# A change to a kernel

A Trainium2 kernel in raw Bass. Each change is traced through the code before it is run; then its result is given, and at the end why.

## The inputs

The reference program's inputs, by name, type and shape:

~~~text
x: float32 [16, 128, 256]
ctx_512: float32 [16, 128, 128]
itok_BxS2xS_0_7: int32 [16, 128, 128]
L0_attn_Wq: float32 [256, 256]
L0_attn_bq: float32 [256]
L0_attn_Wk: float32 [256, 256]
L0_attn_bk: float32 [256]
L0_attn_Wv: float32 [256, 256]
L0_attn_bv: float32 [256]
L0_attn_Wo: float32 [256, 256]
L0_attn_bo: float32 [256]
L0_xattn_proj_in: float32 [8, 512, 256]
L0_xattn_proj_out: float32 [8, 256, 512]
L0_ffn_weight: float32 [256, 256]
~~~

## The kernel

This version passes the check below. Parts that the changes do not touch are left out, as marked.

~~~python
from contextlib import ExitStack
import concourse.bass as bass
from concourse import mybir
ALU = mybir.AluOpType
ACT = mybir.ActivationFunctionType
AX_X = mybir.AxisListType.X
F32 = mybir.dt.float32
BF16 = mybir.dt.bfloat16
F16 = mybir.dt.float16
I32 = mybir.dt.int32
P = 128
BATCH, SEQ, D = 16, 128, 256
HEADS = 16
DH = D // HEADS
TOPK = 32
EXPERTS, HIDDEN = 8, 512
CD = D // P
CH = HIDDEN // P
UB = 2
UT = UB * SEQ
UNITS = BATCH // UB
HG = P // DH
GROUPS = HEADS // HG
TILES = UB * GROUPS
QB = P // HG
BLOCKS = SEQ // QB
FREE_BLOCKS = TOPK // QB
HALF = BLOCKS // 2
STRIP = 32
STRIPS = [slice(i, i + STRIP) for i in range(0, P, STRIP)]
SH = STRIP // DH
VW = DH + 1
SCALE = DH ** -0.5
EPS = 1e-5
MASKED = -1e30
TAKEN = -3e38
ROUND = 1.5 * 2.0 ** 23
QPOS, QNEG = 7, 8
RING_STEPS = 2 * EXPERTS
STAGED = 2
RING = 6
EXPONENT = 1 << 23
def keys(j):
    return QB * (j + 1)
def pitch(half):
    return QB * (HALF * (half + 1) - 1)
def score_at(j):
    half, i = divmod(j, HALF)
    return (HI_FROM if half else 0) + pitch(half) * i
def prob_at(j):
    return 64 * j if j < HALF else 64 * HALF + P * (j - HALF)
P_COLS = prob_at(BLOCKS)
SEL_FROM = prob_at(FREE_BLOCKS)
HI_FROM = pitch(0) * (HALF - 1) + keys(HALF - 1)
S_COLS = HI_FROM + pitch(1) * (HALF - 1) + keys(BLOCKS - 1)
LO_FROM = 512 - HI_FROM
ROUNDS = TOPK // 8
STAGES = 2 * ROUNDS - 1
SEL_GROUP = (BLOCKS - FREE_BLOCKS) // 2
SEL_STEPS = 2 * STAGES
def expert_steps():
    steps = [("L1", 0, 0), ("L1", 0, 1)]
    for e in range(1, EXPERTS):
        steps += [("L1", e, 0), ("L2", e - 1, 0), ("L1", e, 1), ("L2", e - 1, 1)]
    return steps + [("L2", EXPERTS - 1, 0), ("L2", EXPERTS - 1, 1)]
SLOTS = 4 * EXPERTS
STEADY = {
# ... lines 68 to 78 left out
FIRST = STEADY | {
# ... lines 80 to 88 left out
SECOND = STEADY | {
    "shift2": -1, "copy_scores": -4.75, "select": 4.5, "pace": 0.5, "copy_probs": 8.75, "ln1_apply": 42.5,
    "h_low": -0.5, "ffn": 90.25, "ffn_scale": 90, "spread_q": -14, "copy_q4t": 87.5, "ln1_stats": 41, "keep": 6.75,
    "x1t_high": 40.75, "shift3": -2, "turn_probs": 8.25, "turn_x1": 42, "x2t_low": 79.75, "out_proj": 38.5,
    "rstd3": 98.5, "ln3_stats": 99.75, "turn_o": 37.25, "load_ctx": 46.5, "ln2_stats": 75.75, "copy_ot": 37.5,
    "turn_q4": 87.75, "normalise": 13.5, "ln3_apply": 107.25, "copy_q": -10.5, "copy_probs2": 10.25, "load_x": 19,
    "gate_scale": 46.25, "rstd1": 36.75, "copy_v": 41.75, "gate_sums": 31.75, "quantise": 82, "load_xt": -10.5,
    "gated_add": -1, "copy_k": -20.25, "to_q4": 84.75, "k": 19, "turn_probs2": 9,
}
LAST = STEADY | {
    "shift2": 0, "normalise": 11.75, "x_plus_bo": 20.25, "gate_sums": 31.5, "experts": 43.75, "copy_probs": 8.75,
    "turn_probs2": 9, "shift1": 0.25, "copy_k": -11, "ffn": 94.75, "out_proj": 38.5, "attend": 13.5, "to_q4": 87.25,
    "rstd2": 76.75, "copy_scores": -6, "ffn_residual": 78.5, "exp": 5, "ffn_scale": 88, "turn_o": 37.25,
    "turn_x2": 77.5, "copy_q4t": 89.25, "ln3_stats": 99.25, "copy_v": 32, "rstd1": 39.25, "store": 116.25,
    "ln1_apply": 41, "ln2_apply": 76.75, "quantise": 85.25, "ln2_stats": 71.5, "v": 11.75, "load_xt": -11.75,
    "gate_scale": 49.75, "x2t_high": 82.5, "spread_q": -13.5, "rstd3": 98.75, "keep": 7.75, "copy_q": -12.25,
    "ln1_stats": 37.5, "hadamard": 81.5, "k": 25, "x2t_low": 81.25, "gate_out": -0.5,
}
PREP_SLOTS = 6.0
PREP = {
    "load_w": 14.5, "w_squares": 0.75, "w_sum": 1.5, "w_scale": 2.75, "w_high": 3.75, "w1_low": 1, "w2_low": 5.25,
    "ffn_abs": -8.25, "ffn_sum": 1, "ffn_ternary": 43.5,
}
AHEAD = {
    "load_xa": 6.25, "k": -0.25, "copy_k": -0.25, "v": 0.75, "copy_v": 1.25, "at1": 10, "at2": 13.75, "at3": 17.5,
    "at4": 24.5, "at5": 43.5, "at6": 55, "at7": 117.75,
}
TILE_STEPS = (("pe", "scores"), ("act", "copy_scores"), ("act", "exp"), ("dve", "keep"), ("pe", "attend"),
              ("dve", "normalise"))
UNIT_STEPS = (
    ("sp", "load_xt"), ("pe", "q"), ("act", "copy_q"), ("pe", "k"), ("act", "copy_k"), ("pe", "v"), ("act", "copy_v"),
    ("sp", "load_ctx"), ("sp", "load_x"), ("pool", "x_plus_bo"), ("pe", "turn_o"), ("act", "copy_ot"),
    ("pe", "out_proj"), ("dve", "ln1_stats"), ("pool", "rstd1"), ("dve", "ln1_apply"), ("pe", "turn_x1"),
    ("act", "x1t_high"), ("dve", "x1t_low"), ("dve", "gate_scale"),
    ("dve", "ln2_stats"), ("pool", "rstd2"), ("dve", "ln2_apply"), ("pe", "turn_x2"), ("act", "x2t_high"),
    ("dve", "x2t_low"), ("pe", "hadamard"), ("dve", "quantise"), ("act", "to_q4"), ("pe", "turn_q4"),
    ("act", "copy_q4t"), ("pe", "ffn"), ("dve", "ffn_scale"), ("pool", "ffn_residual"), ("dve", "ln3_stats"),
    ("pool", "rstd3"), ("dve", "ln3_apply"), ("sp", "store"),
)
AHEAD_STEPS = (("sp", "load_xa"), ("pe", "k"), ("act", "copy_k"), ("pe", "v"), ("act", "copy_v"))
PREP_STEPS = (("sp", "load_w"), ("act", "w_squares"), ("pe", "w_sum"), ("dve", "w_scale"), ("act", "w_high"),
              ("pool", "w1_low"), ("pool", "w2_low"))
def build_schedule():
    placed = []
    def put(slot, engine, name, v, *args):
        placed.append((slot, (engine, name, v, args)))
    for v in range(UNITS):
        at = FIRST if v == 0 else SECOND if v == 1 else LAST if v == UNITS - 1 else STEADY
        base = SLOTS * v
        for i, (kind, e, z) in enumerate(expert_steps()):
            s = base + at["experts"] + i
            put(s, "pe", kind, v, e, z)
            if kind == "L1":
                put(s + at["relu"], "act", "relu", v, e, z)
                put(s + at["h_low"], "pool", "h_low", v, e, z)
            elif z == 1:
                put(s + at["gate_out"], "act", "gate_out", v, e)
                put(s + at["gated_add"], "pool", "gated_add", v, e)
        for k in range(TILES):
            tile = base + SLOTS // TILES * k + at[f"shift{k}"]
# ... lines 149 to 153 left out
            for half, n in enumerate(("", "2")):
                put(tile + at["turn_probs" + n], "pe", "turn_probs", v, k, half)
                put(tile + at["copy_probs" + n], "act", "copy_probs", v, k, half)
            put(base + at["spread_q"] + k, "pool", "spread_q", v, k)
        for b in range(UB):
            put(base + at["gate_sums"] + b, "dve", "gate_sums", v, b)
# ... lines 160 to 174 left out
SCHEDULE = build_schedule()
def decoder_layer(nc, x, xt, ctx_w, itok, wqt, bq, wkt, bk, wvt, bv, wot, bo, w1t, w2t, ffnt,
                  c_ident, c_hadamard, c_causal, c_heads, out):
    with ExitStack() as stack:
        def sb(name, shape, dt=F32):
            return stack.enter_context(nc.sbuf_tensor(name, shape, dt))
        def sem(name):
            return stack.enter_context(nc.semaphore(name))
        def bank(name):
            return stack.enter_context(nc.psum_tensor(name, [P, 512], F32))
# ... lines 185 to 209 left out
        kt_sb = sb("kt_sb", [P, RING, GROUPS, UT])
        q_spread = sb("q_spread", [P, TILES, BLOCKS, SH, QB])
        v_sb = sb("v_sb", [P, RING, UB * HEADS, VW])
        s_sb = sb("s_sb", [P, 2, S_COLS])
        top8 = sb("top8", [P, 2, BLOCKS, 8])
        next8 = sb("next8", [P, BLOCKS, 8])
        neg_max = sb("neg_max", [P, 2, BLOCKS])
        taken = sb("taken", [P, P_COLS])
        p_sb = sb("p_sb", [P, 2, P_COLS])
        pt_sb = sb("pt_sb", [P, 2, HG, BLOCKS, QB])
        rsum = sb("rsum", [P, HG])
        o_sb = sb("o_sb", [P, UB, D])
        ot_sb = sb("ot_sb", [P, CD, UT])
        x_sb = sb("x_sb", [P, UB, D])
        xb_sb = sb("xb_sb", [P, UB, D])
        t1 = sb("t1", [P, UB, D])
        t3 = sb("t3", [P, UB, D])
        stats = sb("stats", [P, 3, UB, 6])
        meanvar = sb("meanvar", [P, 3, UB, 2])
        var_eps = sb("var_eps", [P, 3, UB])
        rstd = sb("rstd", [P, 3, UB])
        x1 = sb("x1", [P, UB, D])
        x1t_hi, x1t_lo = sb("x1t_hi", [P, CD, UT], F16), sb("x1t_lo", [P, CD, UT], F16)
        x2 = sb("x2", [P, UB, D])
        x2t_hi, x2t_lo = sb("x2t_hi", [P, CD, UT], F16), sb("x2t_lo", [P, CD, UT], F16)
        out_sb = sb("out_sb", [P, UB, D])
        had_sb, ffn_sb = out_sb, x2
        ctx_sb = sb("ctx_sb", [P, UB, SEQ])
        itok_sb = sb("itok_sb", [P, UB, SEQ], I32)
        gate_part = sb("gate_part", [P, UB, EXPERTS, SEQ], BF16)
        gate_raw = sb("gate_raw", [P, UB, EXPERTS])
        gate = sb("gate", [P, UB, EXPERTS])
        h_raw = sb("h_raw", [P, 2, 2, UT])
        h_hi, h_lo = sb("h_hi", [P, 2, CH, UT], F16), sb("h_lo", [P, 2, CH, UT], F16)
        go_sb = sb("go_sb", [P, 2, UB, D])
        acc = sb("acc", [P, UB, D])
        amax = sb("amax", [P, UB])
        xscale = sb("xscale", [P, UB])
        xscale_inv = sb("xscale_inv", [P, UB])
        rounded = sb("rounded", [P, UB, D])
        clipped = sb("clipped", [P, UB, D])
        q4 = sb("q4", [P, UB, D], BF16)
        q4t = sb("q4t", [P, CD, UT], BF16)
        tmp_a, tmp_b = rounded, clipped
        f_sb = rounded
        ps_s = stack.enter_context(nc.psum_tensor("ps_s", [P, 1024], F32))
# ... lines 256 to 259 left out
        misc_h = ps_misc[:, :].bitcast(BF16)
        s_const, s_qk, s_vo, s_ffnw = sem("s_const"), sem("s_qk"), sem("s_vo"), sem("s_ffnw")
        w_loaded = [sem(f"w_loaded{i}") for i in range(STAGED)]
        w_squared, w_summed, w_step, w_high_ready, w1_low_step, w2_low_step, w2_low_ready, w_undo_step, had_cast = (
            sem(n) for n in ("w_squared", "w_summed", "w_step", "w_high_ready", "w1_low_step", "w2_low_step",
                             "w2_low_ready",
                             "w_undo_step", "had_cast"))
        s_xt, s_xa, s_x, s_ctx, s_store = sem("xt_loaded"), sem("xa_loaded"), sem("x_loaded"), sem("ctx_loaded"), sem("out_stored")
        zeroed, pool_const, cast_done, ffn_prep, ffn_abs, ffn_sum = (
            sem("zeroed"), sem("pool_const"), sem("cast_done"), sem("ffn_prep"), sem("ffn_abs"), sem("ffn_sum"))
        q_ready, k_ready, v_ready, s_ready, pt_ready, pv_ready = (
            sem(n) for n in ("q_ready", "k_ready", "v_ready", "s_ready", "pt_ready", "pv_ready"))
        ot_ready, y_ready, x1t_ready, l1_done, l2_done = (
            sem(n) for n in ("ot_ready", "y_ready", "x1t_ready", "l1_done", "l2_done"))
        x2t_ready, xh_ready, q4t_ready, f_ready = (
            sem(n) for n in ("x2t_ready", "xh_ready", "q4t_ready", "f_ready"))
        q_copied, k_copied, v_copied, s_copied, pt_copied, ot_copied = (
            sem(n) for n in ("q_copied", "k_copied", "v_copied", "s_copied", "pt_copied", "ot_copied"))
        x1t_high, x2t_high, q4t_copied, relu_done, e_ready, q4_ready = (
            sem(n) for n in ("x1t_high", "x2t_high", "q4t_copied", "relu_done", "e_ready", "q4_ready"))
        x1t_low, x2t_low, w1_low_ready = sem("x1t_low"), sem("x2t_low"), sem("w1_low_ready")
        max_ready, nmax_ready, sel_step, p_ready, rsum_ready, o_ready = (
            sem(n) for n in ("max_ready", "nmax_ready", "sel_step", "p_ready", "rsum_ready", "o_ready"))
        t1_ready, t3_ready, gate_summed, gate_ready, go_done, acc_done = (
            sem(n) for n in ("t1_ready", "t3_ready", "gate_summed", "gate_ready", "go_done", "acc_done"))
        x1_ready, x2_ready, out_ready = sem("x1_ready"), sem("x2_ready"), sem("out_ready")
        stat_step = [sem(f"stat_step{i}") for i in range(3)]
        dve_held, pool_held, act_held, pe_held = (
            sem("dve_held"), sem("pool_held"), sem("act_held"), sem("pe_held"))
        s_zeroed = sem("s_zeroed")
        quant_step, inv_ready, f_scaled = sem("quant_step"), sem("inv_ready"), sem("f_scaled")
        spread_ready, xb_ready, h_low_done = sem("spread_ready"), sem("xb_ready"), sem("h_low_done")
        eps_added = [sem(f"eps_added{i}") for i in range(3)]
        rstd_ready = [sem(f"rstd_ready{i}") for i in range(3)]
        MISC = {
            "q": (q_copied, 1, lambda k: 1), "k": (k_copied, 1, lambda k: 1), "v": (v_copied, 1, lambda k: 1),
            "attend": (o_ready, TILES, lambda k: k + 1), "turn_o": (ot_copied, 1, lambda k: 1),
            "out_proj": (t1_ready, 1, lambda k: 1), "turn_x1": (x1t_low, 1, lambda k: 1),
            "turn_x2": (x2t_low, 1, lambda k: 1),
            "hadamard": (quant_step, 4, lambda k: 3), "turn_q4": (q4t_copied, 1, lambda k: 1),
            "ffn": (f_scaled, 1, lambda k: 1),
        }
        def walk(engine, step, eng):
            for e, name, v, args in SCHEDULE:
                if e == engine:
                    step(name, v, *args)
        def wait(eng, s, value):
            if value > 0:
                eng.wait_ge(s, value)
        block = stack.enter_context(nc.Block())
        @block.sync
        def _(sp):
            def rows(a):
                return a.rearrange("(c p) n -> p c n", p=P)
            def load_xt(v):
                wait(sp, q_ready, v)
                if v == 1:
                    sp.wait_ge(k_ready, 1)
                    sp.wait_ge(v_ready, 1)
                sp.dma_start(xt_sb[:, :, :], rows(xt)[:, :, v * UT:(v + 1) * UT]).then_inc(s_xt, 16)
            def step(name, v, *args):
                if name == "load_xt":
                    if v > 0:
                        load_xt(v)
                elif name == "load_xa":
                    wait(sp, k_ready, v if v > 1 else 0)
                    wait(sp, v_ready, v if v > 1 else 0)
                    sp.dma_start(xa_sb[:, :, :], rows(xt)[:, :, v * UT:(v + 1) * UT]).then_inc(s_xa, 16)
                elif name == "load_x":
                    wait(sp, xb_ready, v)
                    sp.dma_start(x_sb[:, :, :], x.rearrange("b s d -> s b d")[:, v * UB:(v + 1) * UB, :])\
                        .then_inc(s_x, 16)
                elif name == "load_ctx":
                    wait(sp, gate_summed, UB * v)
                    sp.dma_start(ctx_sb[:, :, :], ctx_w.rearrange("b s k -> s b k")[:, v * UB:(v + 1) * UB, :])\
                        .then_inc(s_ctx, 16)
                    sp.dma_start(itok_sb[:, :, :], itok.rearrange("b s k -> s b k")[:, v * UB:(v + 1) * UB, :])\
                        .then_inc(s_ctx, 16)
                elif name == "load_w":
                    e, = args
                    wait(sp, w1_low_ready, e - STAGED + 1)
                    wait(sp, w2_low_ready, e - STAGED + 1)
                    sp.dma_start(w1_raw[:, e % STAGED, :, :], rows(w1t[e])).then_inc(w_loaded[e % STAGED], 16)
                    sp.dma_start(w2_raw[:, e % STAGED, :, :], rows(w2t[e])).then_inc(w_loaded[e % STAGED], 16)
                elif name == "store":
                    sp.wait_ge(out_ready, v + 1)
                    sp.dma_start(out.rearrange("b s d -> s b d")[:, v * UB:(v + 1) * UB, :], out_sb[:, :, :])\
                        .then_inc(s_store, 16)
            sp.dma_start(wq_sb[:, :, :], rows(wqt)).then_inc(s_qk, 16)
            load_xt(0)
            sp.dma_start(wk_sb[:, :, :], rows(wkt)).then_inc(s_qk, 16)
            for dst, src in ((bq_sb, bq), (bk_sb, bk), (head_mask, c_heads), (causal, c_causal), (ident, c_ident)):
                sp.dma_start(dst[:, :], src[:, :]).then_inc(s_const, 16)
            sp.dma_start(wv_sb[:, :, :], rows(wvt)).then_inc(s_vo, 16)
            sp.dma_start(ffn_sb[:, :, :], rows(ffnt)).then_inc(s_ffnw, 16)
# ... lines 355 to 359 left out
            walk("sp", step, sp)
            sp.wait_ge(s_store, 16 * (UNITS + 1))
        CONSTS = 5 * 16
        @block.gpsimd
        def _(pool):
            nc.gpsimd.memset(minus_half[:, :], -0.5)
            nc.gpsimd.memset(ones[:, :], 1.0)
            nc.gpsimd.memset(v_sb[:, :, :, DH:VW], 1.0)
            nc.gpsimd.memset(pt_sb[:, :, :, :, :], 0.0).then_inc(pool_const, 1)
            pool.wait_ge(s_const, CONSTS)
            def step(name, v, *args):
                if name == "spread_q":
                    k, = args
                    b, g = divmod(k, GROUPS)
                    pool.wait_ge(q_copied, v + 1)
                    wait(pool, s_ready, TILES * (v - 1) + k + 1)
                    q_in = qt_sb[:, g, b * SEQ:(b + 1) * SEQ].rearrange("p (j a q) -> p j a q", a=1, q=QB)
                    nc.gpsimd.tensor_tensor(
                        q_spread[:, k, :, :, :], q_in.broadcast_to([P, BLOCKS, SH, QB]),
                        head_mask[:, :].rearrange("p (a h c) -> p a h c", a=1, c=1).broadcast_to([P, BLOCKS, SH, QB]),
                        ALU.mult).then_inc(spread_ready, 1)
                elif name == "x_plus_bo":
                    pool.wait_ge(s_x, 16 * (v + 1))
                    if v == 0:
                        pool.wait_ge(s_vo, 64)
                    wait(pool, t1_ready, v)
                    for b in range(UB):
                        last = nc.gpsimd.tensor_tensor(xb_sb[:, b, :], x_sb[:, b, :], bo_sb[:, :], ALU.add)
                    last.then_inc(xb_ready, 1)
                elif name == "h_low":
                    e, z = args
                    i = RING_STEPS * v + 2 * e + z
                    pool.wait_ge(relu_done, 2 * i + 2)
                    wait(pool, l2_done, RING_STEPS * v + 2 * e - 2)
                    nc.gpsimd.tensor_tensor(h_lo[:, e % 2, 2 * z:2 * z + 2, :], h_raw[:, z, :, :],
                                            h_hi[:, e % 2, 2 * z:2 * z + 2, :], ALU.subtract)\
                        .then_inc(h_low_done, 1)
                elif name in ("w1_low", "w2_low"):
                    e, = args
                    i, raw, hi, lo, step_done, ready = (
                        (0, w1_raw, w1_hi, w1_lo, w1_low_step, w1_low_ready) if name == "w1_low" else
                        (1, w2_raw, w2_hi, w2_lo, w2_low_step, w2_low_ready))
                    pool.wait_ge(w_high_ready, 2 * e + i + 1)
                    nc.gpsimd.tensor_scalar(raw[:, e % STAGED, :, :], raw[:, e % STAGED, :, :],
                                            w_pow[:, e, i:i + 1], 1.0, ALU.mult, ALU.mult).then_inc(step_done, 1)
                    pool.wait_ge(step_done, e + 1)
                    nc.gpsimd.tensor_tensor(lo[:, e, :, :], raw[:, e % STAGED, :, :], hi[:, e, :, :],
                                            ALU.subtract).then_inc(ready, 1)
                elif name == "gated_add":
                    e, = args
                    pool.wait_ge(go_done, EXPERTS * v + e + 1)
                    prev = x1 if e == 0 else acc
                    wait(pool, acc_done, EXPERTS * v + e)
                    if e == 0:
                        wait(pool, x2_ready, v)
                    nc.gpsimd.tensor_tensor(acc[:, :, :], go_sb[:, e % 2, :, :], prev[:, :, :], ALU.add)\
                        .then_inc(acc_done, 1)
                elif name == "ffn_residual":
                    pool.wait_ge(f_scaled, v + 1)
                    wait(pool, out_ready, v)
                    nc.gpsimd.tensor_tensor(t3[:, :, :], f_sb[:, :, :], x2[:, :, :], ALU.add).then_inc(t3_ready, 1)
                elif name in ("rstd1", "rstd2", "rstd3"):
                    i = int(name[-1]) - 1
                    pool.wait_ge(stat_step[i], 2 * (v + 1))
                    pool.sem_inc(pool_held, 1)
                    nc.gpsimd.tensor_scalar(var_eps[:, i, :], meanvar[:, i, :, 1], EPS, None, ALU.add)\
                        .then_inc(eps_added[i], 1)
                    pool.wait_ge(eps_added[i], v + 1)
                    nc.gpsimd.tensor_tensor(rstd[:, i, :], var_eps[:, i, :], minus_half[:, :], ALU.pow)\
                        .then_inc(rstd_ready[i], 1)
            walk("pool", step, pool)
        @block.scalar
        def _(act):
            act.wait_ge(s_const, CONSTS)
            act.activation(ident_h[:, :], ident[:, :], ACT.Copy)
            act.activation(causal_h[:, :], causal[:, :], ACT.Copy).then_inc(cast_done, 1)
            def step(name, v, *args):
                n = TILES * v + args[0] if name in ("exp", "copy_scores", "copy_probs") else None
                if name == "copy_q":
                    act.wait_ge(q_ready, v + 1)
                    wait(act, spread_ready, TILES * v)
                    for g in range(GROUPS):
                        last = act.activation(qt_sb[:, g, :], ps_misc[:, g * UT:(g + 1) * UT], ACT.Identity,
                                              bias=bq_sb[:, g:g + 1])
                    last.then_inc(q_copied, 1)
                elif name == "copy_k":
                    act.wait_ge(k_ready, v + 1)
                    wait(act, s_ready, TILES * (v - RING + 1))
                    for g in range(GROUPS):
                        last = act.activation(kt_sb[:, v % RING, g, :], ps_misc[:, g * UT:(g + 1) * UT], ACT.Identity,
                                              bias=bk_sb[:, g:g + 1])
                    last.then_inc(k_copied, 1)
                elif name == "copy_v":
                    act.wait_ge(v_ready, v + 1)
                    wait(act, pv_ready, TILES * (v - RING + 1))
                    act.activation(v_sb[:, v % RING, :, 0:DH], ps_misc[:, :].rearrange("p (h d) -> p h d", d=DH),
                                   ACT.Copy).then_inc(v_copied, 1)
                elif name == "copy_scores":
                    k, = args
                    wait(act, p_ready, n - 1)
                    act.wait_ge(s_ready, n + 1)
                    act.activation(s_sb[:, k % 2, :], ps_s[:, LO_FROM:LO_FROM + S_COLS], ACT.Copy).then_inc(s_copied, 1)
                elif name == "exp":
                    k, = args
                    act.wait_ge(max_ready, n + 1)
                    act.sem_inc(act_held, 1)
                    act.activation(neg_max[:, k % 2, :], top8[:, k % 2, :, 0], ACT.Copy, scale=-SCALE)\
                        .then_inc(nmax_ready, 1)
                    act.wait_ge(nmax_ready, n + 1)
                    wait(act, pt_ready, 2 * n - 2)
                    if n < TILES * UNITS - 1:
                        act.wait_ge(s_copied, n + 2)
                    for j in range(BLOCKS):
                        m, at = QB * (j + 1), prob_at(j)
                        dst = p_sb[:, k % 2, at:at + m] if j < FREE_BLOCKS else ps_e[:, at - SEL_FROM:at - SEL_FROM + m]
                        last = act.activation(dst, s_sb[:, k % 2, score_at(j):score_at(j) + m], ACT.Exp,
                                              bias=neg_max[:, k % 2, j:j + 1], scale=SCALE)
                    last.then_inc(e_ready, 1)
                elif name == "copy_probs":
                    k, half = args
                    rows = P if half else P // 2
                    act.wait_ge(pt_ready, 2 * n + half + 1)
                    wait(act, pv_ready, n - 1)
                    act.activation(
                        pt_sb[0:rows, k % 2, :, HALF * half:HALF * (half + 1), :].rearrange("p h j q -> p j h q"),
                        ps_pt[0:rows, :].rearrange("p (j h q) -> p j h q", h=HG, q=QB), ACT.Copy)\
                        .then_inc(pt_copied, 1)
                elif name == "copy_ot":
                    act.wait_ge(ot_ready, v + 1)
                    if v == 0:
                        act.wait_ge(s_vo, 64)
                    for c in range(CD):
                        last = act.activation(ot_sb[:, c, :], ps_misc[:, c * UT:(c + 1) * UT], ACT.Identity,
                                              bias=bv_sb[:, c:c + 1])
                    last.then_inc(ot_copied, 1)
                elif name in ("x1t_high", "x2t_high"):
                    ready, dst, done = ((x1t_ready, x1t_hi, x1t_high) if name == "x1t_high"
                                        else (x2t_ready, x2t_hi, x2t_high))
                    act.wait_ge(ready, v + 1)
                    act.activation(dst[:, :, :], ps_misc[:, :].rearrange("p (c t) -> p c t", c=CD), ACT.Copy)\
                        .then_inc(done, 1)
                elif name == "relu":
                    e, z = args
                    i = RING_STEPS * v + 2 * e + z
                    act.wait_ge(l1_done, i + 1)
                    wait(act, l2_done, RING_STEPS * v + 2 * e - 2)
                    act.activation(h_hi[:, e % 2, 2 * z:2 * z + 2, :],
                                   ps_z[z][:, :].rearrange("p (c t) -> p c t", c=2), ACT.Relu)\
                        .then_inc(relu_done, 1)
# ... lines 509 to 512 left out
                elif name == "gate_out":
                    e, = args
                    act.wait_ge(l2_done, RING_STEPS * v + 2 * e + 2)
                    if e == 0:
                        act.wait_ge(gate_ready, v + 1)
                    wait(act, acc_done, EXPERTS * v + e - 1)
                    for b in range(UB):
                        last = act.activation(go_sb[:, e % 2, b, :], ps_o[e % 2][:, b * D:(b + 1) * D], ACT.Copy,
                                              scale=gate[:, b, e:e + 1])
                    last.then_inc(go_done, 1)
                elif name == "ffn_abs":
                    act.wait_ge(s_ffnw, 32)
                    act.activation(tmp_a[:, :, :], ffn_sb[:, :, :], ACT.Abs).then_inc(ffn_abs, 1)
                    act.activation(had_h[:, :, :], had_sb[:, :, :], ACT.Copy).then_inc(had_cast, 1)
                elif name == "w_squares":
                    e, = args
# ... lines 529 to 533 left out
                elif name == "w_high":
                    e, = args
                    act.wait_ge(w_step, 3 * (e + 1))
                    act.activation(w1_hi[:, e, :, :], w1_raw[:, e % STAGED, :, :], ACT.Copy,
                                   scale=w_pow[:, e, 0:1]).then_inc(w_high_ready, 1)
                    act.activation(w2_hi[:, e, :, :], w2_raw[:, e % STAGED, :, :], ACT.Copy,
                                   scale=w_pow[:, e, 1:2]).then_inc(w_high_ready, 1)
                elif name == "to_q4":
                    act.wait_ge(quant_step, 4 * (v + 1))
                    act.activation(q4[:, :, :], clipped[:, :, :], ACT.Copy, bias=-ROUND).then_inc(q4_ready, 1)
                elif name == "copy_q4t":
                    act.wait_ge(q4t_ready, v + 1)
# ... lines 546 to 549 left out
        def _(pe):
            misc_before = [None]
            def take_misc(name, v, k=0):
                if misc_before[0] is not None:
                    s, per_unit, count, v0, k0 = misc_before[0]
                    pe.wait_ge(s, v0 * per_unit + count(k0))
                misc_before[0] = (*MISC[name], v, k)
            def project(w, x_in, ready):
                for g in range(GROUPS):
                    for c in range(CD):
                        last = pe.matmul(ps_misc[:, g * UT:(g + 1) * UT], w[:, c, g * P:(g + 1) * P],
                                         x_in[:, c, :], start=c == 0, stop=c == CD - 1)
                last.then_inc(ready, 1)
            def wait_for_x(v):
                if v == 0:
                    pe.wait_ge(s_xt, 16)
                else:
                    pe.wait_ge(s_xa, 16 * v)
                return xt_sb if v == 0 else xa_sb
            def rows_by(lhs_parts, rhs, ready):
                terms = [(lhs, c) for c in range(CD) for lhs in lhs_parts]
                for b in range(UB):
                    for n, (lhs, c) in enumerate(terms):
                        last = pe.matmul(ps_misc[:, b * D:(b + 1) * D], lhs[:, c, b * SEQ:(b + 1) * SEQ],
                                         rhs[:, c, :], start=n == 0, stop=n == len(terms) - 1)
                last.then_inc(ready, 1)
            def turn(src, idn, ready, dst):
                for c in range(CD):
                    for b in range(UB):
                        last = pe.transpose(dst[:, c * UT + b * SEQ:c * UT + (b + 1) * SEQ],
                                            src[:, b, c * P:(c + 1) * P], idn[:, :])
                last.then_inc(ready, 1)
            def step(name, v, *args):
                if name in MISC:
# ... lines 584 to 657 left out
                elif name == "turn_x1":
                    pe.wait_ge(x1_ready, v + 1)
                    turn(x1, ident, x1t_ready, ps_misc)
                elif name == "L1":
# ... lines 662 to 676 left out
                elif name == "L2":
# ... lines 678 to 681 left out
                    pe.wait_ge(h_low_done, RING_STEPS * v + 2 * e + 2)
                    wait(pe, go_done, EXPERTS * v + e - 1)
                    if v == 0 and e == 0:
                        pe.wait_ge(w_step, 3 * EXPERTS - 2)
                        pe.wait_ge(ffn_prep, 1)
                    terms = [(h, w, c) for c in range(CH) for h, w in ((h_lo, w2_hi), (h_hi, w2_lo), (h_hi, w2_hi))]
# ... lines 688 to 717 left out
        def _(dve):
            V = nc.vector
            def layernorm_stats(i, src, v):
                for b in range(UB):
                    last = V.bn_stats(stats[:, i, b, :], src[:, b, :])
                last.then_inc(stat_step[i], 1)
                dve.wait_ge(stat_step[i], 2 * v + 1)
                dve.sem_inc(dve_held, 1)
                for b in range(UB):
                    last = V.bn_aggr(meanvar[:, i, b, :], stats[:, i, b, :])
                last.then_inc(stat_step[i], 1)
            def layernorm_apply(i, dst, src, v, ready):
                dve.wait_ge(rstd_ready[i], v + 1)
                dve.sem_inc(dve_held, 1)
                for b in range(UB):
                    last = V.tensor_scalar(dst[:, b, :], src[:, b, :], meanvar[:, i, b, 0:1], rstd[:, i, b:b + 1],
                                           ALU.subtract, ALU.mult)
                last.then_inc(ready, 1)
            def step(name, v, *args):
                if name == "first_max":
# ... lines 738 to 746 left out
                elif name == "select":
# ... lines 748 to 752 left out
                    for i, j in enumerate(range(FREE_BLOCKS, BLOCKS)):
# ... lines 754 to 761 left out
                        elif r == 0:
                            last = V.match_replace(t, top8[:, k % 2, j, :],
                                                   s_sb[:, k % 2, score_at(j):score_at(j) + m], TAKEN)
                        else:
                            last = V.match_replace(t, next8[:, j, :], t, TAKEN)
                        if i % SEL_GROUP == SEL_GROUP - 1:
                            last.then_inc(sel_step, 1)
                elif name == "keep":
# ... lines 770 to 774 left out
                    V.scalar_tensor_tensor(p_sb[:, k % 2, SEL_FROM:P_COLS], taken[:, SEL_FROM:P_COLS], TAKEN, ps_e,
                                           ALU.is_equal, ALU.mult).then_inc(p_ready, 1)
                elif name == "normalise":
                    k, = args
                    n = TILES * v + k
                    b, g = divmod(k, GROUPS)
                    dve.wait_ge(pv_ready, n + 1)
                    wait(dve, ot_ready, v)
                    pv = ps_misc[:, 0:HG * VW].rearrange("p (h c) -> p h c", c=VW)
                    V.reciprocal(rsum[:, :], pv[:, :, DH]).then_inc(rsum_ready, 1)
                    dve.wait_ge(rsum_ready, n + 1)
                    V.tensor_tensor(o_sb[:, b, g * P:(g + 1) * P].rearrange("p (h c) -> p h c", c=DH),
                                    pv[:, :, 0:DH],
                                    rsum[:, :].rearrange("p (h a) -> p h a", a=1).broadcast_to([P, HG, DH]),
                                    ALU.mult).then_inc(o_ready, 1)
                elif name == "ln1_stats":
                    dve.wait_ge(y_ready, v + 1)
                    dve.wait_ge(xb_ready, v + 1)
                    wait(dve, x1_ready, v)
                    V.tensor_tensor(t1[:, :, :], ps_misc[:, :].rearrange("p (b n) -> p b n", b=UB),
                                    xb_sb[:, :, :], ALU.add).then_inc(t1_ready, 1)
                    dve.wait_ge(t1_ready, v + 1)
                    layernorm_stats(0, t1, v)
                elif name == "ln1_apply":
                    wait(dve, x1t_ready, v)
                    wait(dve, acc_done, EXPERTS * (v - 1) + 1)
                    layernorm_apply(0, x1, t1, v, x1_ready)
                elif name == "gate_sums":
                    b, = args
                    dve.wait_ge(s_ctx, 32 * (v + 1))
                    for e in range(EXPERTS):
                        last = V.scalar_tensor_tensor(gate_part[:, b, e, :], itok_sb[:, b, :], float(e),
                                                      ctx_sb[:, b, :], ALU.is_equal, ALU.mult,
                                                      accum_out=gate_raw[:, b, e:e + 1])
                    last.then_inc(gate_summed, 1)
                elif name == "gate_scale":
                    dve.wait_ge(gate_summed, UB * (v + 1))
                    dve.wait_ge(w_undo_step, 2)
                    wait(dve, go_done, EXPERTS * v)
                    undo = w_undo[:, :].rearrange("p (b e) -> p b e", b=1).broadcast_to([P, UB, EXPERTS])
                    V.tensor_tensor(gate[:, :, :], gate_raw[:, :, :], undo, ALU.mult).then_inc(gate_ready, 1)
                elif name in ("x1t_low", "x2t_low"):
                    high, hi, lo, done = ((x1t_high, x1t_hi, x1t_lo, x1t_low) if name == "x1t_low"
                                          else (x2t_high, x2t_hi, x2t_lo, x2t_low))
                    dve.wait_ge(high, v + 1)
                    V.tensor_tensor(lo[:, :, :], ps_misc[:, :].rearrange("p (c t) -> p c t", c=CD), hi[:, :, :],
                                    ALU.subtract).then_inc(done, 1)
                elif name == "ffn_ternary":
                    dve.wait_ge(ffn_sum, 1)
                    V.tensor_scalar(wscale[:, :], ps_o[1][:, 0:D], 1.0 / D, 1e-5, ALU.mult, ALU.max)\
                        .then_inc(ffn_prep, 1)
                    dve.wait_ge(ffn_prep, 1)
                    for c in range(CD):
                        V.scalar_tensor_tensor(tmp_a[:, c, :], wscale[:, :], 0.5, ffn_sb[:, c, :], ALU.mult,
                                               ALU.is_lt)
                        last = V.scalar_tensor_tensor(tmp_b[:, c, :], wscale[:, :], -0.5, ffn_sb[:, c, :], ALU.mult,
                                                      ALU.is_gt)
                    last.then_inc(ffn_prep, 1)
# ... lines 833 to 835 left out
                elif name == "w_scale":
# ... lines 837 to 844 left out
                    V.tensor_scalar(w_pow[:, e, :].bitcast(I32), w_half[:, e, :], -float(EXPONENT),
                                    190.0 * EXPONENT, ALU.mult, ALU.add).then_inc(w_step, 1)
                    if e == EXPERTS - 1:
                        dve.wait_ge(w_step, 3 * EXPERTS)
                        V.tensor_scalar(w_inv[:, :, :].bitcast(I32), w_pow[:, :, :].bitcast(I32), -1.0,
                                        254.0 * EXPONENT, ALU.mult, ALU.add).then_inc(w_undo_step, 1)
                        dve.wait_ge(w_undo_step, 1)
                        V.tensor_tensor(w_undo[:, :], w_inv[:, :, 0], w_inv[:, :, 1], ALU.mult)\
                            .then_inc(w_undo_step, 1)
                elif name == "ln2_stats":
                    dve.wait_ge(acc_done, EXPERTS * (v + 1))
                    layernorm_stats(1, acc, v)
                elif name == "ln2_apply":
                    wait(dve, x2t_ready, v)
                    wait(dve, t3_ready, v)
                    if v == 0:
                        dve.wait_ge(ffn_prep, 3)
                    layernorm_apply(1, x2, acc, v, x2_ready)
                elif name == "quantise":
                    dve.wait_ge(xh_ready, v + 1)
# ... lines 865 to 868 left out
                    dve.wait_ge(quant_step, 4 * v + 1)
                    V.tensor_scalar(xscale[:, :], amax[:, :], 1e-5, 1.0 / QPOS, ALU.max, ALU.mult)\
                        .then_inc(quant_step, 1)
                    dve.wait_ge(quant_step, 4 * v + 2)
                    V.reciprocal(xscale_inv[:, :], xscale[:, :]).then_inc(inv_ready, 1)
                    dve.wait_ge(inv_ready, v + 1)
                    for b in range(UB):
                        last = V.tensor_scalar(rounded[:, b, :], xh[:, b, :], xscale_inv[:, b:b + 1], ROUND,
                                               ALU.mult, ALU.add)
                    last.then_inc(quant_step, 1)
                    dve.wait_ge(quant_step, 4 * v + 3)
                    V.tensor_scalar(clipped[:, :, :], rounded[:, :, :], ROUND - QNEG, ROUND + QPOS, ALU.max,
                                    ALU.min).then_inc(quant_step, 1)
                elif name == "ffn_scale":
                    dve.wait_ge(f_ready, v + 1)
                    wait(dve, t3_ready, v)
                    for b in range(UB):
                        last = V.scalar_tensor_tensor(f_sb[:, b, :], ps_misc[:, b * D:(b + 1) * D],
                                                      xscale[:, b:b + 1], wscale[:, :], ALU.mult, ALU.mult)
                    last.then_inc(f_scaled, 1)
                elif name == "ln3_stats":
                    dve.wait_ge(t3_ready, v + 1)
                    layernorm_stats(2, t3, v)
                elif name == "ln3_apply":
                    dve.wait_ge(s_store, 16 * (v + 1))
                    layernorm_apply(2, out_sb, t3, v, out_ready)
            V.memset(ps_s[:, :], 0.0).then_inc(s_zeroed, 1)
            for b in (taken, p_sb):
                last = V.memset(b[:], 0.0)
            last.then_inc(zeroed, 1)
            dve.wait_ge(zeroed, 1)
            walk("dve", step, dve)
_INPUTS = ["x", "xt", "ctx_w", "itok", "wqt", "bq", "wkt", "bk", "wvt", "bv", "wot", "bo", "w1t", "w2t", "ffnt",
           "c_ident", "c_hadamard", "c_causal", "c_heads"]
def kernel(x, ctx_512, itok_BxS2xS_0_7, L0_attn_Wq, L0_attn_bq, L0_attn_Wk, L0_attn_bk, L0_attn_Wv, L0_attn_bv,
           L0_attn_Wo, L0_attn_bo, L0_xattn_proj_in, L0_xattn_proj_out, L0_ffn_weight):
    import numpy as np
    import concourse.bacc as bacc
    from concourse import mybir as mb
    from concourse.bass_utils import run_bass_kernel_spmd
    had = np.array([[1.0]])
    while had.shape[0] < D:
        had = np.block([[had, had], [had, -had]])
    def by_chunk(bias):
        return np.asarray(bias).reshape(CD, P).T
    row, col = np.arange(P)[:, None], np.arange(P)[None, :]
    arrays = {
        "x": x, "xt": np.asarray(x).reshape(BATCH * SEQ, D).T, "ctx_w": np.asarray(ctx_512).transpose(0, 2, 1),
# ... lines 917 to 925 left out
        "c_causal": np.tile(np.where(col[:, :QB] > row % QB, MASKED, 0.0), (1, HALF)).astype(np.float32),
# ... lines 927 to 930 left out
    args = [nc.dram_tensor(n, a.shape, mb.dt.from_np(a.dtype), kind="ExternalInput").ap() for n, a in arrays.items()]
    out = nc.dram_tensor("out", (BATCH, SEQ, D), mb.dt.float32, kind="ExternalOutput").ap()
# ... lines 933 to 936 left out
~~~

## The check

Each version is built for the chip and then run in the instruction-level simulator with its race detector on. The run must end, and the outputs must be finite and agree with the reference within bounds. A version can fail by a data race, a semaphore race, a deadlock, NaN or inf, wrong values, a read of memory that it has not written, or a refusal by the build. The simulator fills memory that was never written with NaN and refuses most reads of bytes that still belong to an earlier tile.

## Change 1, to the kernel above

~~~diff
--- before.py
+++ after.py
@@ -118,7 +118,7 @@
 UNIT_STEPS = (
     ("sp", "load_xt"), ("pe", "q"), ("act", "copy_q"), ("pe", "k"), ("act", "copy_k"), ("pe", "v"), ("act", "copy_v"),
     ("sp", "load_ctx"), ("sp", "load_x"), ("pool", "x_plus_bo"), ("pe", "turn_o"), ("act", "copy_ot"),
-    ("pe", "out_proj"), ("dve", "ln1_stats"), ("pool", "rstd1"), ("dve", "ln1_apply"), ("pe", "turn_x1"),
+    ("pe", "out_proj"), ("dve", "ln1_stats"), ("pool", "rstd1"), ("act", "ln1_apply"), ("pe", "turn_x1"),
     ("act", "x1t_high"), ("dve", "x1t_low"), ("dve", "gate_scale"),
     ("dve", "ln2_stats"), ("pool", "rstd2"), ("dve", "ln2_apply"), ("pe", "turn_x2"), ("act", "x2t_high"),
     ("dve", "x2t_low"), ("pe", "hadamard"), ("dve", "quantise"), ("act", "to_q4"), ("pe", "turn_q4"),
@@ -228,6 +228,7 @@
         meanvar = sb("meanvar", [P, 3, UB, 2])
         var_eps = sb("var_eps", [P, 3, UB])
         rstd = sb("rstd", [P, 3, UB])
+        minus_mean = sb("minus_mean", [P, 3, UB])
         x1 = sb("x1", [P, UB, D])
         x1t_hi, x1t_lo = sb("x1t_hi", [P, CD, UT], F16), sb("x1t_lo", [P, CD, UT], F16)
         x2 = sb("x2", [P, UB, D])
@@ -291,6 +292,7 @@
         spread_ready, xb_ready, h_low_done = sem("spread_ready"), sem("xb_ready"), sem("h_low_done")
         eps_added = [sem(f"eps_added{i}") for i in range(3)]
         rstd_ready = [sem(f"rstd_ready{i}") for i in range(3)]
+        centred = [sem(f"centred{i}") for i in range(3)]
         MISC = {
             "q": (q_copied, 1, lambda k: 1), "k": (k_copied, 1, lambda k: 1), "v": (v_copied, 1, lambda k: 1),
             "attend": (o_ready, TILES, lambda k: k + 1), "turn_o": (ot_copied, 1, lambda k: 1),
@@ -424,7 +426,10 @@
                     pool.sem_inc(pool_held, 1)
                     nc.gpsimd.tensor_scalar(var_eps[:, i, :], meanvar[:, i, :, 1], EPS, None, ALU.add)\
                         .then_inc(eps_added[i], 1)
-                    pool.wait_ge(eps_added[i], v + 1)
+                    if i == 0:
+                        nc.gpsimd.tensor_scalar(minus_mean[:, i, :], meanvar[:, i, :, 0], -1.0, None, ALU.mult)\
+                            .then_inc(eps_added[i], 1)
+                    pool.wait_ge(eps_added[i], (2 if i == 0 else 1) * (v + 1))
                     nc.gpsimd.tensor_tensor(rstd[:, i, :], var_eps[:, i, :], minus_half[:, :], ALU.pow)\
                         .then_inc(rstd_ready[i], 1)
             walk("pool", step, pool)
@@ -433,6 +438,15 @@
             act.wait_ge(s_const, CONSTS)
             act.activation(ident_h[:, :], ident[:, :], ACT.Copy)
             act.activation(causal_h[:, :], causal[:, :], ACT.Copy).then_inc(cast_done, 1)
+            def layernorm_apply(i, dst, src, v, ready):
+                act.wait_ge(rstd_ready[i], v + 1)
+                for b in range(UB):
+                    last = act.activation(dst[:, b, :], src[:, b, :], ACT.Identity, bias=minus_mean[:, i, b:b + 1])
+                last.then_inc(centred[i], 1)
+                act.wait_ge(centred[i], v + 1)
+                for b in range(UB):
+                    last = act.activation(dst[:, b, :], dst[:, b, :], ACT.Copy, scale=rstd[:, i, b:b + 1])
+                last.then_inc(ready, 1)
             def step(name, v, *args):
                 n = TILES * v + args[0] if name in ("exp", "copy_scores", "copy_probs") else None
                 if name == "copy_q":
@@ -484,6 +498,10 @@
                         pt_sb[0:rows, k % 2, :, HALF * half:HALF * (half + 1), :].rearrange("p h j q -> p j h q"),
                         ps_pt[0:rows, :].rearrange("p (j h q) -> p j h q", h=HG, q=QB), ACT.Copy)\
                         .then_inc(pt_copied, 1)
+                elif name == "ln1_apply":
+                    wait(act, x1t_ready, v)
+                    wait(act, acc_done, EXPERTS * (v - 1) + 1)
+                    layernorm_apply(0, x1, t1, v, x1_ready)
                 elif name == "copy_ot":
                     act.wait_ge(ot_ready, v + 1)
                     if v == 0:
@@ -795,10 +813,6 @@
                                     xb_sb[:, :, :], ALU.add).then_inc(t1_ready, 1)
                     dve.wait_ge(t1_ready, v + 1)
                     layernorm_stats(0, t1, v)
-                elif name == "ln1_apply":
-                    wait(dve, x1t_ready, v)
-                    wait(dve, acc_done, EXPERTS * (v - 1) + 1)
-                    layernorm_apply(0, x1, t1, v, x1_ready)
                 elif name == "gate_sums":
                     b, = args
                     dve.wait_ge(s_ctx, 32 * (v + 1))
~~~

### Trace

1. The diff, in order.
 - `UNIT_STEPS`: `ln1_apply` changes its engine tag from "dve" to "act". No slot table is altered.
 - SBUF: adds `minus_mean` `[P, 3, UB]`, F32, 24 bytes per partition.
 - Semaphores: adds `centred[0..2]`.
 - Pool, `rstd*`: for i == 0 a second `tensor_scalar` writes `minus_mean[:, 0, :]` and increments `eps_added[0]`. The wait value becomes 2(v+1) for i == 0.
 - ACT: a new `layernorm_apply` reads `t1`, `minus_mean` and `rstd`, writes `x1` twice, and uses `rstd_ready`, `centred` and `x1_ready`.
 - ACT `step`: an `ln1_apply` branch with waits on `x1t_ready` and `acc_done`.
 - DVE `step`: the same branch is removed, together with its `rstd_ready[0]`, `x1t_ready` and `acc_done` waits and one `dve_held` increment.

2. Pool counts. For i = 0 each unit makes two increments of `eps_added[0]`: 2 after v=0, 4 after v=1, 16 after v=7. The waits ask for 2, 4, ..., 16. Each wait needs every increment issued so far, so a partial set cannot meet it. For i = 1 and 2 there is one increment per unit and the wait is v+1, as before. `rstd_ready[0]` therefore comes after both `var_eps` and `minus_mean` have completed.

3. Who writes `minus_mean` before ACT reads it? The pool instruction with -1.0 and `ALU.mult` does, over `meanvar[:, 0, :, 0]`, which is `[P, 2]` in SBUF. ACT reads it after `act.wait_ge(rstd_ready[i], v + 1)`. The `meanvar` it reads was written by `bn_aggr`, behind `pool.wait_ge(stat_step[i], 2 * (v + 1))`. The RAW chain is closed.

4. Can pool overwrite `minus_mean` or `rstd` for v=1 while ACT still reads them for v=0? Pool needs `stat_step[0] >= 4`. DVE makes that increment only after `wait(dve, x1_ready, v)` with v=1, so `x1_ready >= 1`. That increment is on ACT's last scaled copy. The same wait protects `t1` from the next addition. It also protects `meanvar[:, 0]`, since `x1_ready` follows `rstd_ready[0]`, which follows pool's reads. At v=7 the wait is `x1_ready >= 7`, with the same result.

5. Is `x1` safe? The first ACT pass writes it after `x1t_ready >= v` (the previous `turn_x1`) and `acc_done >= 8(v-1)+1` (the previous e=0 `gated_add`). At v=0 both values are at or below zero and are skipped. At v=1 they are 1 and 1, and at v=7 they are 7 and 49. The second pass reads `x1` in place after `centred[0] >= v+1`. The Trainium skill calls ACT strict FIFO but warns that adjacent instructions do not make a same-engine read-after-write safe. The `centred` wait covers that warning.

6. Are the operands legal? `ACT.Identity` with a `[P, 1]` bias is the form `copy_q` uses. `ACT.Copy` with a `[P, 1]` scale is the form `gate_out` uses. Source and destination are SBUF F32, `[128, 256]` per b. The value is (t1 - mean) * rstd, the same as the DVE subtract and mult apart from rounding.

7. What did the removed DVE block provide to later DVE steps? `x1t_low` has its own `x1t_high` wait, which comes after `x1t_ready`. `gate_scale` carries `gate_summed`, `w_undo_step` and `go_done`. `ln1_stats` carries `x1_ready`. In these printed lines no consumer loses its ordering.

8. The remaining effect is the place of `ln1_apply` in the ACT queue. `walk` goes through `SCHEDULE` in order and emits only the entries whose engine is its own. Entries carry a slot, `placed.append((slot, (engine, name, v, args)))`. The lines that place `UNIT_STEPS` and sort are left out (partly left out: `build_schedule`). The printed parts show keys named after each step, and every printed `put` uses base plus such a key. A slot key is the only ordering information printed.

9. On ACT `ln1_apply` now has a neighbour it feeds: `x1t_high`. The tables need checking for each unit kind. For v=1 the table is `SECOND`, which gives `"ln1_apply": 42.5`, `"x1t_high": 40.75` and `"turn_x1": 42`. With base = SLOTS * 1 = 32 the slots are 72.75 for `x1t_high`, 74 for `turn_x1` and 74.5 for `ln1_apply`. Both ACT steps have v=1.

10. Did that order matter before? `x1t_high` sat on ACT, `turn_x1` on PE and `ln1_apply` on DVE. A slot fixed the order only within its own queue, so ACT reaching `x1t_high` early merely blocked there until DVE and PE caught up. Other pairs show the same freedom: `rstd1` at 36.75 is on pool and `ln1_stats` at 41 is on DVE. Inversions across engines are harmless as long as they close no cycle; one inside an engine is not.

11. Following v=1 by hand on the new ACT queue:
 - ACT reaches `x1t_high` at slot 72.75 and runs `act.wait_ge(ready, v + 1)`, that is `x1t_ready >= 2`.
 - `x1t_ready` is incremented once per unit, by `turn(x1, ident, x1t_ready, ps_misc)`. After unit 0 it is 1.
 - PE's v=1 `turn_x1` first runs `pe.wait_ge(x1_ready, v + 1)`, that is `x1_ready >= 2`.
 - `x1_ready` is incremented only at the end of `layernorm_apply(0, x1, t1, v, x1_ready)`. After unit 0 it is 1 at most.
 - The v=1 call is on ACT at slot 74.5, behind the wait for `x1t_ready >= 2`.

 ACT waits for PE, PE waits for a later ACT instruction, and no other engine increments either semaphore.

12. Could another increment release it? `x1t_high` takes its `ready` from the `(x1t_ready, x1t_hi, x1t_high)` tuple, and only `turn_x1` signals that semaphore in the printed code. Unit 2's `turn_x1` is later on PE and needs `x1_ready >= 3`. The cycle stays closed.

13. Other unit kinds. `LAST` gives `ln1_apply` 41, but its `x1t_high` comes from `STEADY`, which is left out, as is the body of `FIRST`. They are undecided and not needed, because v=1 is built with `SECOND` in every run.

14. Space: 24 bytes per partition is small growth. The full total cannot be formed from the printed lines.

15. Weighing. The data paths, counts and operands of the new arithmetic close. The ACT queue holds v=1 `x1t_high` ahead of the `ln1_apply` it depends on through PE. If the hidden placement follows the slots, as the printed part does, the stall is independent of timing and comes before any output check. The remaining doubt is only whether the hidden lines reorder the entries. The forecast is a deadlock at unit 1.

Verdict before the run: it deadlocks (chance of passing: 4 in 100).

### Result

The version deadlocked.

~~~text
DeadlockException: Deadlock detected!
simulate(): machine quiescent with 15 timeline(s) still parked — deadlock:
  Core 0: ACT waits for PE, PE waits for ACT.
  Core 0: ACT is stuck at I-1525 (Activation, kernel.py:517): x1t_ready (Sem134) is 1 and must be >= 2. PE I-4484 (Matmult, kernel.py:597) would add 1, but comes 3 instructions after I-4481, where PE is stuck; 6 more instructions would add to it.
  Core 0: PE is stuck at I-4481 (Matmult, kernel.py:597): x1_ready (Sem168) is 1 and must be >= 2. ACT I-1537 (Activation, kernel.py:448) would add 1, but comes 8 instructions after I-1525, where ACT is stuck; 6 more instructions would add to it.
  Core 0: PL is stuck at I-370 (EventSemaphore, just before kernel.py:417): go_done (Sem166) is 6 and must be >= 7. ACT I-1529 (Activation, kernel.py:538) would add 1, but comes 3 instructions after I-1525, where ACT is stuck; 57 more instructio
~~~

## Trying a fix

Step 11 found it: ACT I-1525 is unit 1's x1t_high, awaiting x1t_ready 2; PE I-4481 awaits x1_ready 2, due from later ACT I-1537. PL is collateral; its line is cut. The slot of ln1_apply must precede x1t_high in every unit, so build_schedule caps it.

~~~diff
--- before.py
+++ after.py
@@ -135,4 +135,5 @@
     for v in range(UNITS):
         at = FIRST if v == 0 else SECOND if v == 1 else LAST if v == UNITS - 1 else STEADY
+        at = at | {"ln1_apply": min(at["ln1_apply"], at["x1t_high"] - 0.05)}
         base = SLOTS * v
         for i, (kind, e, z) in enumerate(expert_steps()):
~~~

Unit 1 gets 40.7 against 40.75, so ln1_apply precedes x1t_high on ACT. Its inputs were already needed by x1t_high before the change, and ACT reached x1t_high with PE held at turn_x1. Counts and space stay. The hidden placement likely reads this table; an ACT entry between the pair, or a hidden slot of units 2 to 7 that closes another cycle, remains the risk. A pass is likelier. Chance of passing: 82 in 100.

The patched version deadlocked.

~~~text
DeadlockException: Deadlock detected!
simulate(): machine quiescent with 14 timeline(s) still parked — deadlock:
  Core 0: PE waits for ACT, ACT waits for PE.
  Core 0: PE is stuck at I-5306 (Matmult, kernel.py:598): x1_ready (Sem168) is 2 and must be >= 3. ACT I-1763 (Activation, kernel.py:449) would add 1, but comes 9 instructions after I-1750, where ACT is stuck; 5 more instructions would add to it.
  Core 0: ACT is stuck at I-1750 (EventSemaphore, just before kernel.py:498): pt_ready (Sem130) is 24 and must be >= 25. PE I-5315 (Matmult, kernel.py:656) would add 1, but comes 8 instructions after I-5306, where PE is stuck; 39 more instructions would add to it.
[cut]
~~~

### A second try, on top of the first

The first fault is gone: x1_ready reaches 2, so unit 1 passes; the cap fell short for unit 2. PE I-5306 is unit 2's turn_x1 and needs x1_ready 3, from ACT I-1763, the end of ln1_apply. ACT waits before it, at I-1750, for pt_ready 25. By 2 * n + half + 1 that is n 12, half 0: copy_probs of unit 3, tile 0. Its turn_probs is PE I-5315, after turn_x1. On DVE ln1_apply did not queue behind copy_probs; its move to ACT did that. The same slip can occur at any ACT reader of later PE output. So ln1_apply must precede the first ACT entry fed by PE work at or after that unit's turn_x1; the inputs of ln1_apply were available there before the change. Ordering the finished SCHEDULE needs no hidden slots. The message is cut after these lines.

~~~diff
--- before.py
+++ after.py
@@ -174,5 +174,22 @@
         put(PREP[name], engine, name, 0)
     return [step for _, step in sorted(placed, key=lambda x: x[0])]
-SCHEDULE = build_schedule()
+FED_BY = {
+    "copy_q": "q", "copy_k": "k", "copy_v": "v", "copy_scores": "scores", "copy_probs": "turn_probs",
+    "copy_ot": "turn_o", "x1t_high": "turn_x1", "relu": "L1", "gate_out": "L2",
+}
+def hoist_ln1_apply(schedule):
+    schedule = list(schedule)
+    for v in range(UNITS):
+        turned = schedule.index(("pe", "turn_x1", v, ()))
+        late = {entry[1:] for entry in schedule[turned:] if entry[0] == "pe"}
+        at = schedule.index(("act", "ln1_apply", v, ()))
+        for i, (engine, name, u, args) in enumerate(schedule[:at]):
+            if engine == "act" and name in FED_BY:
+                fed = args + (1,) if name == "gate_out" else args
+                if (FED_BY[name], u, fed) in late:
+                    schedule.insert(i, schedule.pop(at))
+                    break
+    return schedule
+SCHEDULE = hoist_ln1_apply(build_schedule())
 def decoder_layer(nc, x, xt, ctx_w, itok, wqt, bq, wkt, bk, wvt, bv, wot, bo, w1t, w2t, ffnt,
                   c_ident, c_hadamard, c_causal, c_heads, out):
~~~

In unit 2 ln1_apply moves ahead of copy_probs for n 12. ACT got there with PE held at turn_x1, so no earlier ACT entry needs later PE work, and before the change DVE ran ln1_apply with no more ACT work than that. Counts and space stay. The risks are a hidden entry with other arguments, an indirect dependency through DVE or pool in units 3 to 7, and a race that the deadlock hid. These weigh less than the periodic layout. Chance of passing: 84 in 100.

The patched version passed the check.

The pass confirms the order in all eight units; neither run shows where later units would have stopped. The patch cures the fault and keeps `ln1_apply` on ACT. Entries it overtakes now wait for `rstd_ready[0]`. `FED_BY` omits `x2t_high`, `copy_q4t` and paths through DVE or Pool. It includes `x1t_high`, so the first try's cap may be redundant, untested. The patched version was not run on a chip.

## Why change 1 failed

The rule is that one queue's waits are met in order, which is in the messages' instruction order and in the Trainium skill's strict FIFO for ScalarE. Before the change, `ln1_apply` ran on DVE, so an early `x1t_high` only made ACT idle.

The second fault follows the same rule across units. PE's queue is in order too: an ACT entry that needs PE work placed after a unit's `turn_x1` depends on that unit's `ln1_apply`, even if it belongs to the next unit. A chip would hang too (not run).

The trace in hindsight. The forecast was right. Steps 9 and 11 decided it. Step 8 rested on the left-out sort in `build_schedule`. The context lines of the second try's diff print that sort, and the place of I-1537 after I-1525 shows that ACT follows the slots here. Step 13 left `FIRST` and `STEADY` undecided. The counts of 1 show that unit 0 got through; the first try showed that unit 2, built with `STEADY`, deadlocks against `copy_probs` of unit 3 even with the cap. Whether `x1t_high` also came before `ln1_apply` there without the cap is not shown. Step 9 looked only at the neighbour that `ln1_apply` feeds in its own unit. The first run did not test steps 2 to 6 for all units; the patched version's pass bears them out for all units in the simulator.

To carry over. When a step moves to another engine in a kernel whose queues are ordered by slot tables, compare its slot in each unit's table with those of the steps already on that engine. It must come before those that depend on it and after those that it depends on. A dependence may run through a third engine, may come only from the order of that engine's queue, and may reach into another unit.
